# A change to a kernel

A Trainium2 kernel in Tile for eight cores. Each change is traced through the code before it is run; then its result is given, and at the end why.

## The reference

~~~python
import numpy as np
import jax
import jax.numpy as jnp
def _softmax(x, axis=-1):
    return jax.nn.softmax(x, axis=axis)
def _gelu(x):
    return jax.nn.gelu(x, approximate=True)
def _silu(x):
    return jax.nn.silu(x)
def _sigmoid(x):
    return jax.nn.sigmoid(x)
def _layernorm(x, axis=-1, eps=1e-05):
    m = jnp.mean(x, axis=axis, keepdims=True)
    v = jnp.var(x, axis=axis, keepdims=True)
    return (x - m) / jnp.sqrt(v + eps)
def _scatter_add(tgt, idx, src, axis=0):
    return tgt.at[idx].add(src)
def _segment_sum(src, seg, n):
    return jax.ops.segment_sum(src, seg, n)
kernel_name = 'mk_seq_preln_d1_jaxref_r8_70b0e6'
def setup_float32(seed: int=0):
    np.random.seed(seed)
    _w = jnp.asarray
    def _L0_attn_setup():
        import jax, jax.numpy as jnp
        import numpy as np
        B, S, E = (2, 256, 256)
        H = 16
        D = E // H
        def _rope(x):
            s, d = (x.shape[1], x.shape[3])
            pos = jnp.arange(s, dtype=jnp.float32)[:, None]
            theta = jnp.repeat(-jnp.arange(0, d, 2, dtype=jnp.float32) / d, 2)
            theta = jnp.power(10000.0, theta)
            angles = pos * theta[None, :]
            cos = jnp.cos(angles)[None, :, None, :]
            sin = jnp.sin(angles)[None, :, None, :]
            x_shift = jnp.stack((-x[..., 1::2], x[..., ::2]), axis=-1).reshape(x.shape)
            return x * cos + x_shift * sin
        key = jax.random.key(0)
        ks = jax.random.split(key, 9)
        sc = 1.0 / np.sqrt(E)
        return {'x': jax.random.normal(ks[0], (B, S, E), jnp.float32), 'Wq': jax.random.normal(ks[1], (E, E), jnp.float32) * sc, 'bq': jax.random.normal(ks[2], (E,), jnp.float32) * 0.01, 'Wk': jax.random.normal(ks[3], (E, E), jnp.float32) * sc, 'bk': jax.random.normal(ks[4], (E,), jnp.float32) * 0.01, 'Wv': jax.random.normal(ks[5], (E, E), jnp.float32) * sc, 'bv': jax.random.normal(ks[6], (E,), jnp.float32) * 0.01, 'Wo': jax.random.normal(ks[7], (E, E), jnp.float32) * sc, 'bo': jax.random.normal(ks[8], (E,), jnp.float32) * 0.01}
    _L0_attn_in = _L0_attn_setup()
    def _L0_ffn_setup():
        import jax, jax.numpy as jnp
        import numpy as np
        B, S, H, I = (1, 64, 256, 768)
        def _quantized_matmul(x, w, scale):
            wq = w.astype(jnp.float8_e4m3fn).astype(x.dtype)
            y = jnp.einsum('bsi,io->bso', x, wq)
            return y * scale
        key = jax.random.key(0)
        ks = jax.random.split(key, 7)
        return {'x': jax.random.normal(ks[0], (B, S, H), dtype=jnp.float32), 'gate_w': jax.random.normal(ks[1], (H, I), dtype=jnp.float32) * 0.02, 'up_w': jax.random.normal(ks[2], (H, I), dtype=jnp.float32) * 0.02, 'down_w': jax.random.normal(ks[3], (I, H), dtype=jnp.float32) * 0.02, 'gate_scale': jax.random.uniform(ks[4], (I,), dtype=jnp.float32, minval=0.5, maxval=1.5), 'up_scale': jax.random.uniform(ks[5], (I,), dtype=jnp.float32, minval=0.5, maxval=1.5), 'down_scale': jax.random.uniform(ks[6], (H,), dtype=jnp.float32, minval=0.5, maxval=1.5)}
    _L0_ffn_in = _L0_ffn_setup()
    _d = {'L0_attn_x': _L0_attn_in['x'], 'L0_attn_Wq': _L0_attn_in['Wq'], 'L0_attn_bq': _L0_attn_in['bq'], 'L0_attn_Wk': _L0_attn_in['Wk'], 'L0_attn_bk': _L0_attn_in['bk'], 'L0_attn_Wv': _L0_attn_in['Wv'], 'L0_attn_bv': _L0_attn_in['bv'], 'L0_attn_Wo': _L0_attn_in['Wo'], 'L0_attn_bo': _L0_attn_in['bo'], 'L0_ffn_gate_w': _L0_ffn_in['gate_w'], 'L0_ffn_up_w': _L0_ffn_in['up_w'], 'L0_ffn_down_w': _L0_ffn_in['down_w'], 'L0_ffn_gate_scale': _L0_ffn_in['gate_scale'], 'L0_ffn_up_scale': _L0_ffn_in['up_scale'], 'L0_ffn_down_scale': _L0_ffn_in['down_scale']}
    _x0 = _d['L0_attn_x']
    _d['L0_attn_x'] = jax.random.normal(jax.random.fold_in(jax.random.key(0), 1), (1, 1024, 256), dtype=_x0.dtype)
    del _x0
    return _d
def reference_float32(L0_attn_x, L0_attn_Wq, L0_attn_bq, L0_attn_Wk, L0_attn_bk, L0_attn_Wv, L0_attn_bv, L0_attn_Wo, L0_attn_bo, L0_ffn_gate_w, L0_ffn_up_w, L0_ffn_down_w, L0_ffn_gate_scale, L0_ffn_up_scale, L0_ffn_down_scale):
    def _L0_attn_ref(x, Wq, bq, Wk, bk, Wv, bv, Wo, bo):
        import jax, jax.numpy as jnp
        import numpy as np
        B, S, E = (2, 256, 256)
        H = 16
        D = E // H
        def _rope(x):
            s, d = (x.shape[1], x.shape[3])
            pos = jnp.arange(s, dtype=jnp.float32)[:, None]
            theta = jnp.repeat(-jnp.arange(0, d, 2, dtype=jnp.float32) / d, 2)
            theta = jnp.power(10000.0, theta)
            angles = pos * theta[None, :]
            cos = jnp.cos(angles)[None, :, None, :]
            sin = jnp.sin(angles)[None, :, None, :]
            x_shift = jnp.stack((-x[..., 1::2], x[..., ::2]), axis=-1).reshape(x.shape)
            return x * cos + x_shift * sin
        b, s, e = x.shape
        xq = (jnp.einsum('bse,fe->bsf', x, Wq) + bq).reshape(b, s, H, D)
        xk = (jnp.einsum('bse,fe->bsf', x, Wk) + bk).reshape(b, s, H, D)
        xv = (jnp.einsum('bse,fe->bsf', x, Wv) + bv).reshape(b, s, H, D)
        xq = _rope(xq)
        xk = _rope(xk)
        scores = jnp.einsum('bqhd,bkhd->bhqk', xq, xk) / jnp.sqrt(jnp.float32(D))
        causal = jnp.triu(jnp.ones((s, s), bool), k=1)
        scores = jnp.where(causal[None, None], -jnp.inf, scores)
        attn = jax.nn.softmax(scores, axis=-1)
        out = jnp.einsum('bhqk,bkhd->bqhd', attn, xv).reshape(b, s, e)
        return jnp.einsum('bse,fe->bsf', out, Wo) + bo
    def _L0_ffn_ref(x, gate_w, up_w, down_w, gate_scale, up_scale, down_scale):
        import jax, jax.numpy as jnp
        import numpy as np
        B, S, H, I = (1, 64, 256, 768)
        def _quantized_matmul(x, w, scale):
            wq = w.astype(jnp.float8_e4m3fn).astype(x.dtype)
            y = jnp.einsum('bsi,io->bso', x, wq)
            return y * scale
        gate = jax.nn.silu(_quantized_matmul(x, gate_w, gate_scale))
        up = _quantized_matmul(x, up_w, up_scale)
        fuse = gate * up
        return _quantized_matmul(fuse, down_w, down_scale)
    x = L0_attn_x
    x = x + _L0_attn_ref(_layernorm(x, axis=-1), L0_attn_Wq, L0_attn_bq, L0_attn_Wk, L0_attn_bk, L0_attn_Wv, L0_attn_bv, L0_attn_Wo, L0_attn_bo)
    x = x + _L0_ffn_ref(_layernorm(x, axis=-1), L0_ffn_gate_w, L0_ffn_up_w, L0_ffn_down_w, L0_ffn_gate_scale, L0_ffn_up_scale, L0_ffn_down_scale)
    return x
_drawn_inputs = setup_float32
def setup_float32(seed=0):
    import zlib
    import numpy as np
    out = dict(_drawn_inputs(seed))
    spreads = {}
    factors = {'L0_attn_bq': 33.177,
     'L0_attn_bk': 31.291,
     'L0_attn_bv': 5.721,
     'L0_attn_bo': 5.959,
     'L0_ffn_gate_scale': 5.342,
     'L0_ffn_up_scale': 6.194,
     'L0_ffn_down_scale': 6.024}
    for name, (base, spread) in spreads.items():
        noise = np.random.default_rng([zlib.crc32(name.encode()), seed]).standard_normal(out[name].shape)
        drawn = base * np.exp(spread * noise) if base else spread * noise
        out[name] = jnp.asarray(drawn.astype(out[name].dtype))
    for name, factor in factors.items():
        out[name] = (out[name] * factor).astype(out[name].dtype)
    return out
def setup_inputs():
    return {k: jnp.asarray(v).astype(jnp.bfloat16) for k, v in setup_float32(0).items()}
def reference(**inputs):
    out = reference_float32(**{k: v.astype(jnp.float32) for k, v in inputs.items()})
    return jax.tree.map(lambda v: v.astype(jnp.bfloat16), out)
~~~

## The kernel

This version passes the check below.

~~~python
import numpy as np
import ml_dtypes
from contextlib import ExitStack
import concourse.bass as bass
from concourse import mybir
from concourse.libnrt import CoreAddress, get_dma_mask_from_physical, logical_to_physical_core_id
BF = mybir.dt.bfloat16
F32 = mybir.dt.float32
I16 = mybir.dt.int16
ALU = mybir.AluOpType
ACTF = mybir.ActivationFunctionType
NORM2_MAX = 240.0 ** 2
G8 = [list(range(8))]
ALL8 = ("core_a", "core_b", "hbm")
NH, E, FI = 16, 256, 768
def input_shard_spec():
    return {"L0_attn_x": (None, ALL8, None)}
def _const_tables():
    hm = np.zeros((128, 8, 128), np.float32)
    for p in range(128):
        hm[p, p // 16] = 1.0
    d = np.arange(128) % 16
    theta = np.power(10000.0, -(d // 2 * 2).astype(np.float64) / 16.0).astype(np.float32)
    sign = np.where(d % 2 == 0, -1.0, 1.0)
    slot = np.arange(128)
    per = []
    for r in range(8):
        mask = (slot[:, None] <= 8 * np.arange(16)[None, :] + r).astype(np.float64)
        ang = ((128 * r + slot)[None, :].astype(np.float32) * theta[:, None]).astype(np.float64)
        per.append(np.concatenate([np.cos(ang), np.sin(ang) * sign[:, None], mask], axis=1))
    b = lambda a: a.astype(ml_dtypes.bfloat16)
    cen = (np.eye(256) - 1.0 / 256).reshape(2, 128, 256).transpose(1, 0, 2).reshape(128, 512)
    shm = np.where(np.arange(1031)[None, :] - 7 <= 8 * slot[:, None], 0.0, -1e30)
    return b(shm), b(np.concatenate([hm.reshape(128, 1024), cen], axis=1)), b(np.concatenate(per, axis=0))
def kernel(tc, ins, outs):
    nc = tc.nc
    out = outs[0]
    shm_np, hm_np, tab_np = _const_tables()
    shm_d = nc.inline_tensor(shm_np, name="shifted_mask")
    hm_d = nc.inline_tensor(hm_np, name="head_tab")
    tab_d = nc.inline_tensor(tab_np, name="core_tab")
    V, S, P, G, SP = nc.vector, nc.scalar, nc.tensor, nc.gpsimd, nc.sync
    with ExitStack() as st:
        sb = st.enter_context(tc.sbuf_pool(name="sb", bufs=1))
        ps = st.enter_context(tc.psum_pool(name="ps", bufs=1))
        T = lambda shape, dt, name: sb.tile(shape, dt, name=name)
        B = lambda bank, shape, dt, name, off=0: ps.tile(shape, dt, name=name, offset=2048 * bank + off)
        st.enter_context(tc.manual_schedule())
        x_sb = T([128, E], BF, "x_sb"); xs = T([128, 2, E], BF, "xs"); xq_sb = T([128, 2, E], BF, "xq_sb"); bob = T([128, E], BF, "bob")
        tab = T([128, 272], BF, "tab"); ident = T([128, 128], BF, "ident"); hmc = T([128, 1536], BF, "hmc")
        hmx = hmc[:, 0:1024].rearrange("p (h q) -> p h q", h=8)
        cen = hmc[:, 1024:1536].rearrange("p (t e) -> p t e", t=2)
        wk = T([128, 2, E], BF, "wk"); wq = T([128, 2, E], BF, "wq")
        wv = T([128, 2, E], BF, "wv"); wo = T([128, 2, E], BF, "wo")
        brow = T([128, 3, E], BF, "brow"); brs = T([128, 2, E], BF, "brs"); scl = T([128, 384], BF, "scl"); uscol = T([128, 1], BF, "uscol"); usb = T([128, 1], F32, "usb")
        fw = T([128, 768], BF, "fw")
        wt = lambda n: ins[n][:, :].rearrange("(t p) e -> p t e", p=128)
        row = lambda n: ins[n][:].rearrange("(o f) -> o f", o=1)
        V.memset(brow[:], 0.0)
        SP.dma_start(out=x_sb[:], in_=ins["L0_attn_x"][0])
        SP.dma_start(out=bob[:], in_=row("L0_attn_bo").broadcast_to([128, E]))
        S.dma_start(out=wq[:], in_=wt("L0_attn_Wq"))
        S.dma_start(out=wk[:], in_=wt("L0_attn_Wk"))
        for i, b in enumerate(("bq", "bk", "bv")):
            G.dma_start(out=brow[0:1, i, :], in_=row("L0_attn_" + b))
        pid = SP.partition_id()
        S.dma_start(out=wv[:], in_=wt("L0_attn_Wv"))
        SP.dma_start(out=tab[:], in_=tab_d[bass.ds(pid * 128, 128), :])
        SP.dma_start(out=hmc[:], in_=hm_d[:, :])
        SP.dma_start(out=wo[:], in_=wt("L0_attn_Wo"))
        ti = SP.snap(pid * 3 // 4)
        SP.dma_start(out=fw[:, 0:256].rearrange("p (k c) -> p k c", k=2), in_=wt("L0_ffn_gate_w").rearrange("p k (t c) -> t p k c", t=6)[bass.ds(ti, 1)].rearrange("o p k c -> (o p) k c"))
        SP.dma_start(out=fw[:, 256:512].rearrange("p (k c) -> p k c", k=2), in_=wt("L0_ffn_up_w").rearrange("p k (t c) -> t p k c", t=6)[bass.ds(ti, 1)].rearrange("o p k c -> (o p) k c"))
        SP.dma_start(out=fw[:, 512:768], in_=ins["L0_ffn_down_w"][bass.ds(ti * 128, 128), :])
        SP.dma_start(out=scl[:, 0:128], in_=row("L0_ffn_gate_scale")[:, bass.ds(ti * 128, 128)].broadcast_to([128, 128]))
        SP.dma_start(out=uscol[:], in_=ins["L0_ffn_up_scale"][bass.ds(ti * 128, 128)].rearrange("(f o) -> f o", o=1))
        SP.dma_start(out=scl[:, 128:384], in_=row("L0_ffn_down_scale").broadcast_to([128, E]))
        mask = tab[:, 256:272]
        negm = T([128, 1024], BF, "negm")
        dz = T([128, 512], BF, "dz"); V.memset(dz[:], 0.0)
        mhalf = T([128, 1], F32, "mhalf"); V.memset(mhalf[:], -0.5)
        dum = T([128, 1], F32, "dum")
        S.activation(dum[:], mhalf[:], ACTF.Exp)
        onef = T([128, 128], BF, "onef"); V.memset(onef[:], 1.0)
        ones = onef[0:1, :]
        G.affine_select(out=ident[:], in_=onef[:], compare_op=ALU.is_equal, fill=0.0, base=0, pattern=[[-1, 128]], channel_multiplier=1)
        vp = T([128, NH, 17], BF, "vp")
        V.memset(vp[:, :, 16:17], 1.0)
        Pt = [T([128, 8, 128], BF, "P%d" % R) for R in range(8)]
        V.memset(Pt[4][:, :, 0:64], 0.0)
        V.memset(brs[:], 0.0)
        for R in (1, 2, 3):
            V.memset(Pt[R][:, :, 0:16 * R], 0.0)
        dmy = B(7, [128, 512], F32, "dmy")
        def spin(n, w=512, d=None):
            for _ in range(n):
                P.matmul((d or dmy)[:, 0:w], lhsT=dz[:, 0:128], rhs=dz[:, 0:w], start=True, stop=True)
        def ln_stats(src, nm):
            stt = T([128, 6], F32, nm + "s"); mv = T([128, 2], F32, nm + "mv")
            ve = T([128, 1], F32, nm + "ve"); rs = T([128, 1], F32, nm + "rs")
            V.bn_stats(stt[:], src)
            V.bn_aggr(mv[:], stt[:])
            V.tensor_scalar(ve[:], mv[:, 1:2], 1e-5, None, ALU.add)
            G.tensor_tensor(rs[:], ve[:], mhalf[:], ALU.pow)
            return mv, rs
        def ln_apply(dst, src, st_):
            V.tensor_scalar(dst, src, st_[0][:, 0:1], st_[1][:], ALU.subtract, ALU.mult)
        swp = lambda ap: ap.rearrange("p (i s) -> p i s", s=2)[:, :, ::-1]
        def w_transpose(p, w, t):
            for k in range(2):
                P.transpose(p[:, k, :], w[:, t, k * 128:(k + 1) * 128], ident[:])
        def bias_mm(p, bi, half):
            for s in range(2):
                P.matmul(p[:, s, :], lhsT=(brs if s else brow)[:, bi, half * 128:half * 128 + 128], rhs=onef[:], start=(s == 0), stop=False, skip_group_check=True)
        def proj(p, wT, half):
            for s in range(2):
                for k in range(2):
                    P.matmul(p[:, s, :], lhsT=wT[half][s][:, k, :], rhs=xnT[:, k, :], start=False, stop=(k == 1), skip_group_check=True)
        kg = [T([128, 8, 128], BF, "kg%d" % i) for i in range(2)]
        qg = [T([128, 128], BF, "qg%d" % i) for i in range(2)]
        vg = T([128, 8, NH * 17], BF, "vg")
        gug = T([128, 8, 512], BF, "gug"); o1g = T([128, 8, 256], BF, "o1g"); dng = T([128, 8, E], BF, "dng")
        ng = T([128, 8, 32], BF, "ng")
        ccm = tc.collective(replica_groups=G8, shared_outs=[xq_sb[:], kg[0][0:64], kg[0][64:128], qg[0][:], qg[1][:], kg[1][:], vg[:], ng[:], gug[:], o1g[:], dng[:]], sems=9)
        cc = ccm.__enter__()
        sems = cc.sems
        arriving = {}
        def bcast(i, dst, src, **kw):
            inc, dsts = arriving.get(i, (0, []))
            arriving[i] = (inc + cc.remote_dma_broadcast_einops(dst, src, remote_sem=sems[i], **kw), dsts + [dst])
        def acquire(i):
            cc.wait_inc(sems[i], arriving[i][0], acquire=arriving[i][1])
        wTs = {n: [[T([128, 2, 128], BF, "%sT%d%d" % (n, t, s)) for s in range(2)] for t in range(2)] for n in ("wq", "wk")}
        def evac_half(n, t, p):
            S.copy(wTs[n][t][0][:], p[:])
            S.copy(wTs[n][t][1][:].rearrange("p k (i s) -> p k i s", s=2), p[:].rearrange("p k (i s) -> p k i s", s=2)[:, :, :, ::-1])
        spin(5)
        stk = ln_stats(x_sb[:], "lnk")
        xn = T([128, E], BF, "xn"); xnT = T([128, 2, 128], BF, "xnT")
        for R in (7, 6):
            G.memset(Pt[R][:, :, 0:16 * R], 0.0)
        ln_apply(xn[:], x_sb[:], stk)
        V.tensor_copy(brs[0:1].rearrange("p k (i s) -> p (k i) s", s=2), swp(brow[0:1, 0:2, :].rearrange("p k f -> p (k f)")))
        pwT = [B(i, [128, 2, 128], BF, "pw%d" % i) for i in range(4)]
        wl = (("wq", 0, wq), ("wk", 0, wk), ("wq", 1, wq), ("wk", 1, wk))
        def w_prep(i):
            n, t, w = wl[i]
            w_transpose(pwT[i], w, t)
            evac_half(n, t, pwT[i])
        w_prep(0)
        spin(1, 256)
        w_prep(1)
        w_prep(2)
        pq = [B(4, [128, 2, 128], F32, "pq0"), B(0, [128, 2, 128], F32, "pq1")]
        pk = [B(5, [128, 2, 128], F32, "pk0"), B(1, [128, 2, 128], F32, "pk1")]
        xp = B(6, [128, 2, 128], BF, "xp")
        for k in range(2):
            P.transpose(xp[:, k, :], xn[:, k * 128:(k + 1) * 128], ident[:])
        sxb = T([128, 1], F32, "sxb"); mxb = T([128, 1], F32, "mxb")
        V.scalar_tensor_tensor(xs[:, 0, :], x_sb[:], 1.0, bob[:], ALU.mult, ALU.add, accum_out=sxb[:])
        V.tensor_copy(xnT[:], xp[:])
        V.tensor_scalar(mxb[:], sxb[:], 1.0 / E, None, ALU.mult)
        V.tensor_scalar(xs[:, 1, :], xs[:, 0, :], mxb[:], None, ALU.subtract)
        bcast(0, xq_sb[:].rearrange("p t e -> p (t e)"), xs[:].rearrange("p t e -> p (t e)"), rearrange="R (c S) f -> S (R c) f", sizes={"c": 16, "S": 8})
        fe = T([128, 768], BF, "fe"); fq = T([128, 768], BF, "fq")
        w_prep(3)
        bias_mm(pq[0], 0, 0)
        bias_mm(pk[0], 1, 0)
        kT = [T([128, 128], BF, "kT%d" % i) for i in range(2)]
        qs = [T([128, 8, 16], BF, "qs%d" % i) for i in range(2)]
        t_ = {}
        def rmul(p, nm):
            t_[nm] = T([128, 2, 128], BF, "r" + nm)
            V.tensor_tensor(t_[nm][:], p[:], tab[:, 0:256].rearrange("p (s q) -> p s q", s=2), ALU.mult)
        def radd(dst, nm):
            r = (lambda ap: ap.rearrange("p (c s) -> p c s", s=8)) if nm[0] == "q" else (lambda ap: ap)
            V.tensor_tensor(dst, r(t_[nm][:, 0, :]), r(t_[nm][:, 1, :]), ALU.add)
        A2A = dict(rearrange="R p (S c) -> S p (R c)", sizes={"S": 8, "c": 16})
        qbd = [[T([128, 4, 128], BF, "qbd%d%d" % (i, g)) for g in range(2)] for i in range(2)]
        def expand(half):
            for hg in range(2):
                V.tensor_tensor(qbd[half][hg][:], qg[half][:].unsqueeze(1).broadcast_to([128, 4, 128]), hmx[:, 4 * hg:4 * hg + 4, :], ALU.mult)
        proj(pq[0], wTs["wq"], 0)
        rmul(pq[0], "q0")
        proj(pk[0], wTs["wk"], 0)
        rmul(pk[0], "k0")
        radd(qs[0][:].rearrange("p s c -> p c s"), "q0")
        radd(kT[0][:], "k0")
        bcast(1, qg[0][:], qs[0][:].rearrange("p s c -> p (s c)"), **A2A)
        for i, rows in enumerate((slice(0, 64), slice(64, 128))):
            bcast(2 + i, kg[0][rows], kT[0][rows, :], repeat="R p f -> S p R f")
        wvT = T([128, 2, E], BF, "wvT"); woT = T([128, 2, E], BF, "woT"); woc = T([128, 2, E], BF, "woc")
        pwv = B(6, [128, 2, 2, 128], BF, "pwv")
        for t in range(2):
            w_transpose(pwv[:, t], wv, t)
        S.copy(wvT[:].rearrange("p k (t f) -> p t k f", t=2), pwv[:])
        bias_mm(pq[1], 0, 1)
        bias_mm(pk[1], 1, 1)
        proj(pq[1], wTs["wq"], 1)
        rmul(pq[1], "q1")
        proj(pk[1], wTs["wk"], 1)
        rmul(pk[1], "k1")
        acquire(1)
        expand(0)
        pwo = B(2, [128, 2, 2, 128], BF, "pwo"); pwc = B(6, [128, 2, E], F32, "pwc")
        for t in range(2):
            w_transpose(pwo[:, t], wo, t)
        S.copy(woT[:].rearrange("p k (t f) -> p t k f", t=2), pwo[:])
        pv = B(7, [128, E], F32, "pv")
        P.matmul(pv[:], lhsT=onef[:], rhs=brow[:, 2, :], start=True, stop=False)
        for k in range(2):
            P.matmul(pv[:], lhsT=xnT[:, k, :], rhs=wvT[:, k, :], start=False, stop=(k == 1))
        for k in range(2):
            for t in range(2):
                P.matmul(pwc[:, k, :], lhsT=wo[:, t, k * 128:(k + 1) * 128], rhs=cen[:, t, :], start=(t == 0), stop=(t == 1))
        S.copy(vp[:, :, 0:16], pv[:].rearrange("p (h d) -> p h d", d=16))
        S.copy(woc[:], pwc[:])
        G.memset(Pt[5][:, :, 0:80], 0.0)
        bcast(0, vg[:], vp[:].rearrange("p h d -> p (h d)"), repeat="R p f -> S p R f")
        radd(qs[1][:].rearrange("p s c -> p c s"), "q1")
        radd(kT[1][:], "k1")
        bcast(7, qg[1][:], qs[1][:].rearrange("p s c -> p (s c)"), **A2A)
        bcast(4, kg[1][:], kT[1][:], repeat="R p f -> S p R f")
        nrm = T([128, 32], BF, "nrm"); sq = [T([128, 128], BF, "sq%d" % i) for i in range(4)]
        for i, v in enumerate((kT[0][:], kT[1][:], qs[0][:].rearrange("p s c -> p (s c)"), qs[1][:].rearrange("p s c -> p (s c)"))):
            G.tensor_tensor(sq[i][:], v, v, ALU.mult)
        V.tensor_scalar(fe[:].bitcast(I16), fw[:].bitcast(I16), 0x7F80, None, ALU.bitwise_and)
        V.tensor_scalar(fe[:], fe[:], 2.0 ** -6, 24.0, ALU.max, ALU.mult)
        G.tensor_copy(usb[:], uscol[:])
        xbc = xq_sb[:, 1, :]
        def x_bo(p):
            P.matmul(p, lhsT=ident[:], rhs=xq_sb[:, 0, :], start=True, stop=True)
        po = [B(6, [128, 8, 17], F32, "po0"), None]
        def po_zero(half):
            P.matmul(po[half][:].rearrange("p h d -> p (h d)"), lhsT=dz[:, 0:128], rhs=dz[:, 0:136], start=True, stop=True)
        f2 = lambda t: t[:, 0:256].rearrange("p (k c) -> p k c", k=2)
        round_ops = [
            lambda: V.tensor_tensor(fw[:], fw[:], fe[:], ALU.add),
            lambda: (G.tensor_tensor(fw[:, 0:256], fw[:, 0:256], fe[:, 0:256], ALU.subtract),
                     G.tensor_tensor(fq[:, 256:512], fw[:, 256:512], fe[:, 256:512], ALU.subtract),
                     G.tensor_tensor(fw[:, 512:768], fw[:, 512:768], fe[:, 512:768], ALU.subtract)),
            lambda: V.tensor_tensor(f2(fq), f2(fw), scl[:, 0:128].unsqueeze(1).broadcast_to([128, 2, 128]), ALU.mult),
            lambda: V.scalar_tensor_tensor(fq[:, 512:768], fw[:, 512:768], usb[:], scl[:, 128:384], ALU.mult, ALU.mult),
        ]
        chunks = [(0, c) for c in ((4,), (0,), (1, 7), (2, 6), (3, 5))] + [(1, c) for c in ((0,), (1, 7), (2, 6), (3, 5), (4,))]
        SLB = (4, 2, 0)
        wocT = T([128, 2, 128], BF, "wocT"); o1w = T([128, 256], BF, "o1w")
        def woc_transposed():
            pt = B(7, [128, 2, 128], F32, "pwocT")
            for k in range(2):
                for t in range(2):
                    P.matmul(pt[:, k, :], lhsT=cen[:, t, k * 128:(k + 1) * 128], rhs=wo[:, t, 128:256], start=(t == 0), stop=(t == 1))
            V.tensor_copy(wocT[:], pt[:])
        def o1_weights():
            pt = B(7, [128, 256], F32, "po1w")
            for u in range(2):
                for k in range(2):
                    P.matmul(pt[:, u * 128:u * 128 + 128], lhsT=wocT[:, k, :], rhs=fq[:, u * 256 + k * 128:u * 256 + (k + 1) * 128], start=(k == 0), stop=(k == 1))
            V.tensor_copy(o1w[:], pt[:])
        sviews = {}
        def smm(c):
            half, Rs = chunks[c]
            one = Rs == (4,)
            Sp = B(SLB[c % 3], [128, 2, 256 if one else 512], F32, "S%d" % c)
            off = 0
            views = []
            for R in Rs:
                w = 128 - 16 * R
                for hg in range(2):
                    P.matmul(Sp[:, hg, off:off + 4 * w].rearrange("p (h q) -> p h q", h=4), lhsT=kg[half][:, R, :],
                             rhs=qbd[half][hg][:, :, 16 * R:], start=c != 9 or hg == 0, stop=True, skip_group_check=c == 9)
                for hg in range(2 if c == 9 else 0):
                    P.matmul(Sp[:, hg, off:off + 4 * w].rearrange("p (h q) -> p h q", h=4)[:, :, 0:16], lhsT=ident[:], rhs=mneg[:], start=False, stop=True, skip_group_check=True)
                views.append((R, Sp[:, :, off:off + 4 * w].rearrange("p g (h q) -> p g h q", h=4)))
                off += 4 * w
            sviews[c] = views
        def smm_split(c, hg):
            R, rows = chunks[c][1][0], slice(0, 128 if hg else 64)
            w = 128 - 16 * R
            Sp = B(SLB[c] + hg, [128, 4, w], F32, "S%d%d" % (c, hg))
            P.matmul(Sp[:], lhsT=kg[0][rows, R, :], rhs=qbd[0][hg][rows, :, 16 * R:], start=True, stop=True)
            sviews[c, hg] = Sp
        def exps_split(c, hg):
            R = chunks[c][1][0]
            S.activation(Pt[R][:, 4 * hg:4 * hg + 4, 16 * R:], sviews[c, hg][:], ACTF.Exp, scale=0.25)
        def exps(c):
            for R, v in sviews[c]:
                S.activation(Pt[R][:, :, 16 * R:].rearrange("p (g h) q -> p g h q", g=2), v, ACTF.Exp, scale=0.25)
        def masks(c):
            for R in chunks[c][1]:
                dg = Pt[R][:, :, 16 * R:16 * R + 16]
                V.tensor_tensor(dg, dg, mask.unsqueeze(1).broadcast_to([128, 8, 16]), ALU.mult)
        def scores(c):
            smm(c); exps(c); masks(c)
        def pvs(c):
            half, Rs = chunks[c]
            for R in Rs:
                for h in range(8):
                    P.matmul(po[half][:, h, :], lhsT=Pt[R][:, h, :], rhs=vg[:, R, (half * 8 + h) * 17:(half * 8 + h + 1) * 17],
                             start=False, stop=True, skip_group_check=True)
        oT = T([128, 2, 128], BF, "oT")
        def safe_attention():
            sm = T([128, 1024], F32, "sm"); pb = T([128, 1024], BF, "pb"); pbT = T([128, 8, 128], BF, "pbT")
            rm = T([128, 1], F32, "rm"); nb = T([128, 1], F32, "nb")
            for half in range(2):
                pof = pgb[3][:, 0:136].rearrange("p (h d) -> p h d", h=8)
                P.matmul(pgb[3][:, 0:136], lhsT=dz[:, 0:128], rhs=dz[:, 0:136], start=True, stop=True)
                for h in range(8):
                    for b in range(2):
                        P.matmul(pgb[1 + b][:], lhsT=qbd[half][h // 4][:, h % 4, :],
                                 rhs=kg[half][:, 4 * b:4 * b + 4, :].rearrange("p r k -> p (r k)"), start=True, stop=True)
                    for b in range(2):
                        V.tensor_tensor(sm[:, 512 * b:512 * b + 512], pgb[1 + b][:], negm[:, 512 * b:512 * b + 512], ALU.add)
                    V.tensor_reduce(rm[:], sm[:], mybir.AxisListType.X, ALU.max)
                    V.tensor_scalar(nb[:], rm[:], -0.25, None, ALU.mult)
                    S.activation(pb[:], sm[:], ACTF.Exp, bias=nb[:], scale=0.25)
                    ptf = pgb[0][:].bitcast(BF).rearrange("p (r k) -> p r k", r=8)
                    for R in range(8):
                        P.transpose(ptf[:, R, :], pb[:, 128 * R:128 * R + 128], ident[:])
                    V.tensor_copy(pbT[:], ptf)
                    for R in range(8):
                        P.matmul(pof[:, h, :], lhsT=pbT[:, R, :], rhs=vg[:, R, (half * 8 + h) * 17:(half * 8 + h + 1) * 17],
                                 start=False, stop=True, skip_group_check=True)
                rd = T([128, 8], F32, "rdf%d" % half); on = T([128, 8, 16], BF, "onf%d" % half)
                V.reciprocal(rd[:], pof[:, :, 16])
                V.tensor_tensor(on[:], pof[:, :, 0:16], rd[:].unsqueeze(2).broadcast_to([128, 8, 16]), ALU.mult)
                opf = pgb[0][:, 0:64].bitcast(BF)
                P.transpose(opf, on[:].rearrange("p h d -> p (h d)"), ident[:])
                V.tensor_copy(oT[:, half, :], opf)
            for i in (None, 0, 1):
                if i != 1:
                    x1c(i)
                x1cc(i)
                x1(0, i)
                x1(1, i)
            h_copy()
            for g in range(4):
                gu_base(g)
                gu_o1(g)
            stats()
        def normalise(half):
            rd = T([128, 8], F32, "rd%d" % half); on = T([128, 8, 16], BF, "on%d" % half)
            V.reciprocal(rd[:], po[half][:, :, 16])
            V.tensor_tensor(on[:], po[half][:, :, 0:16], rd[:].unsqueeze(2).broadcast_to([128, 8, 16]), ALU.mult)
            return on
        def o_transpose(half, on):
            P.transpose(op[half], on[:].rearrange("p h d -> p (h d)"), ident[:])
            V.tensor_copy(oT[:, half, :], op[half])
        mneg = T([128, 4, 16], BF, "mneg")
        acquire(2)
        smm_split(0, 0)
        smm_split(1, 0)
        exps_split(0, 0)
        exps_split(1, 0)
        acquire(3)
        smm_split(0, 1)
        smm_split(1, 1)
        exps_split(0, 1)
        exps_split(1, 1)
        po_zero(0)
        smm(2)
        woc_transposed()
        masks(0)
        round_ops[0]()
        masks(1)
        round_ops[1]()
        smm(3)
        exps(2)
        pn = B(7, [128, 32], F32, "pn")
        for i in range(4):
            P.matmul(pn[:, 8 * i:8 * i + 8], lhsT=sq[i][:], rhs=hmx[:, :, 0], start=True, stop=True)
        V.tensor_copy(nrm[:], pn[:])
        bcast(5, ng[:], nrm[:], repeat="R p f -> S p R f")
        acquire(7)
        expand(1)
        V.memset(negm[0:1, 0:1], 0.0)
        SP.dma_start(out=negm[:], in_=shm_d[:, bass.ds(7 - pid, 1024)])
        acquire(0)
        pvs(0)
        smm(4)
        exps(3)
        masks(2)
        round_ops[2]()
        bcast(6, gug[:], fq[:, 0:512], repeat="R p f -> S p R f")
        pvs(1)
        acquire(4)
        smm(5)
        exps(4)
        o1_weights()
        bcast(6, o1g[:], o1w[:], repeat="R p f -> S p R f")
        pvs(2)
        smm(6)
        exps(5)
        masks(3)
        acquire(5)
        nm = T([128, 32], BF, "nm"); nmx = T([16, 2], F32, "nmx"); okf = T([16, 1], BF, "okf"); thr = T([16, 1], F32, "thr")
        flag = T([1, 1], mybir.dt.int32, "flag")
        V.memset(thr[:], NORM2_MAX)
        G.tensor_scalar(mneg[:], mask.unsqueeze(1).broadcast_to([128, 4, 16]), 1.0, 1e30, ALU.subtract, ALU.mult)
        V.tensor_reduce(nm[:], ng[:].rearrange("p r c -> p c r"), mybir.AxisListType.X, ALU.max)
        round_ops[3]()
        bcast(8, dng[:], fq[:, 512:768], repeat="R p f -> S p R f")
        exps(6)
        ptn = B(7, [16, 2, 128], BF, "ptn")
        for i in range(2):
            P.transpose(ptn[:, i, :], nm[:, 16 * i:16 * i + 16], ident[:])
        masks(4)
        V.tensor_reduce(nmx[:], ptn[:], mybir.AxisListType.X, ALU.max)
        V.scalar_tensor_tensor(okf[:], nmx[:, 0:1], nmx[:, 1:2], thr[:], ALU.mult, ALU.is_le)
        masks(5)
        masks(6)
        pvs(3)
        smm(7)
        exps(7)
        pvs(4)
        pfl = B(7, [1, 1], F32, "pfl")
        P.matmul(pfl[:], lhsT=okf[:], rhs=onef[0:16, 0:1], start=True, stop=True)
        V.tensor_copy(flag[:], pfl[:])
        on0 = normalise(0)
        smm(8)
        exps(8)
        smm(9)
        po[1] = B(7, [128, 8, 17], F32, "po1")
        po_zero(1)
        t6 = B(6, [128, 512], F32, "t6")
        op = [t6[:, 256:320].bitcast(BF), t6[:, 320:384].bitcast(BF)]
        pvs(5)
        pvs(6)
        masks(7)
        o_transpose(0, on0)
        acquire(6)
        acquire(8)
        ccm.__exit__(None, None, None)
        yg = T([128, 8, E], BF, "yg")
        cc2 = st.enter_context(tc.collective(replica_groups=G8, shared_outs=[yg[:]], sems=3))
        exps(9)
        pcc = B(3, [128, 512], F32, "pcc")
        pc = B(5, [128, 2, 128], F32, "pc")
        pw = [t6[:, 0:128], None]
        def x1c(half):
            for k in range(2):
                cols = slice(k * 128, k * 128 + 128)
                if half is None:
                    P.matmul(pc[:, k, :], lhsT=xq_sb[:, 1, cols], rhs=ident[:], start=k == 0, stop=True, skip_group_check=True)
                else:
                    P.matmul(pc[:, k, :], lhsT=woc[:, half, cols], rhs=oT[:, half, :], start=False, stop=True, skip_group_check=True)
        def x1cc(half):
            if half is None:
                P.matmul(pcc[:, 0:256], lhsT=ident[:], rhs=xq_sb[:, 1, :], start=True, stop=True, skip_group_check=True)
            else:
                P.matmul(pcc[:, 0:256], lhsT=oT[:, half, :], rhs=woc[:, half, :], start=False, stop=True, skip_group_check=True)
        def x1(c, half):
            cols = slice(c * 128, c * 128 + 128)
            if half is None:
                P.matmul(pw[c], lhsT=ident[:], rhs=xq_sb[:, 0, cols], start=True, stop=True, skip_group_check=True)
            else:
                P.matmul(pw[c], lhsT=oT[:, half, :], rhs=woT[:, half, cols], start=False, stop=True, skip_group_check=True)
        hT = T([128, 2, 128], BF, "hT")
        slots = (slice(0, 1), slice(2, 4), slice(4, 7, 2), slice(7, 8))
        width = (1, 2, 2, 1)
        tbank = (2, 0, 1, 4)
        pgb = [B(bank, [128, 512], F32, "pgu%d" % g) for g, bank in enumerate(tbank)]
        pgu = [pgb[g][:, 0:256 * n].rearrange("p (u n c) -> p u n c", u=2, n=n) for g, n in enumerate(width)]
        sq2 = T([128, 257], BF, "sq2"); ve2 = T([128, 1], F32, "ve2"); rs2 = T([128, 1], F32, "rs2")
        def h_copy():
            for k in range(2):
                V.tensor_copy(hT[:, k, :], pc[:, k, :])
        def gu_base(g):
            for k in range(2):
                for u in range(2):
                    P.matmul(pgu[g][:, u], lhsT=hT[:, k, :], rhs=gug[:, slots[g], u * 256 + k * 128:u * 256 + (k + 1) * 128], start=(k == 0 and u == 0), stop=True, skip_group_check=True)
        def gu_o1(g):
            for u in range(2):
                P.matmul(pgu[g][:, u], lhsT=oT[:, 1, :], rhs=o1g[:, slots[g], u * 128:u * 128 + 128], start=False, stop=True, skip_group_check=True)
        def stats():
            S.activation(sq2[:], pcc[:, 0:257], ACTF.Square, scale=1.0 / 16, accum_out=ve2[:])
            G.tensor_tensor(rs2[:], ve2[:], mhalf[:], ALU.pow)
        V.memset(pcc[:, 256:257], (256 * 1e-5) ** 0.5)
        x1c(None)
        pvs(7)
        masks(8)
        x1c(0)
        pvs(8)
        h_copy()
        pvs(9)
        on1 = normalise(1)
        S.activation(dum[:], mhalf[:], ACTF.Silu)
        gu_base(0)
        gu_base(1)
        o_transpose(1, on1)
        x1cc(None)
        x1cc(0)
        gu_base(3)
        x1cc(1)
        stats()
        gu_o1(0)
        gu_o1(1)
        gu_base(2)
        gu_o1(2)
        gu_o1(3)
        pw[1] = B(7, [128, 128], F32, "pwb")[:]
        for c in range(2):
            for i in (None, 0, 1):
                x1(c, i)
        fl = nc.values_load(flag[:], engines=[mybir.EngineType.PE, mybir.EngineType.Activation, mybir.EngineType.DVE, mybir.EngineType.Pool], min_val=0, max_val=16)
        y = T([128, E], BF, "y")
        def ffn(x):
            sgs, pfs = [], []
            for g, n in enumerate(width):
                sg = T([128, n, 128], F32, "sg%d" % g + x); f = T([128, n, 128], BF, "f%d" % g + x)
                S.activation(sg[:], pgu[g][:, 0], ACTF.Silu, scale=rs2[:])
                V.scalar_tensor_tensor(f[:], pgu[g][:, 1], rs2[:], sg[:], ALU.mult, ALU.mult)
                sgs.append(f)
            def f_transpose(g):
                n = width[g]
                pf = pgb[g][:, 0:64 * n].bitcast(BF).rearrange("p (n c) -> p n c", n=n); fT = T([128, n, 128], BF, "fT%d" % g + x)
                for t in range(n):
                    P.transpose(pf[:, t, :], sgs[g][:, t, :], ident[:])
                (S.copy if g < 3 else V.tensor_copy)(fT[:], pf)
                pfs.append(fT)
            def down(g):
                wd = dng[:, slots[g], :]
                for t in range(width[g]):
                    for c in range(2):
                        P.matmul(pw[c], lhsT=pfs[g][:, t, :], rhs=wd[:, t, 128 * c:128 + 128 * c], start=False, stop=True, skip_group_check=True)
            f_transpose(0)
            f_transpose(1)
            f_transpose(2)
            down(0)
            f_transpose(3)
            down(1)
            down(2)
            down(3)
            V.tensor_copy(y[:, 0:128], pw[0])
            S.copy(y[:, 128:256], pw[1])
        with tc.If(fl < 16, preferred_fallthrough_block=False) as cmp:
            safe_attention()
            ffn("s")
        with cmp.Else():
            ffn("f")
        cut = (0, 48, 96, 128)
        eng = mybir.EngineType
        for arm in tc.SwitchCoreId([eng.Pool, eng.SP], n=512):
            rank = arm.logical % 8
            phys = [logical_to_physical_core_id(arm.logical - rank + r, arm.node_id_4) for r in range(8)]
            if rank:
                to = CoreAddress.from_physical(phys[0])
                for a in range(3):
                    rows = slice(cut[a], cut[a + 1])
                    cc2.remote_dma(yg[rows, rank, :], y[rows, :], remote_sem=cc2.sems[a], pid=to.pnc, routing_id=to.rid,
                                   dma_engine_mask=get_dma_mask_from_physical(phys[rank], phys[0]))
            else:
                cc2.wait_entry_barrier(synchronizes=[yg[:]])
                own = out[0].rearrange("(j r) e -> j r e", r=8)
                SP.dma_start(out=own[:, 0, :], in_=y[:])
                n = sum(get_dma_mask_from_physical(p, phys[0]).bit_count() for p in phys[1:])
                for a in range(3):
                    rows = slice(cut[a], cut[a + 1])
                    cc2.wait_inc(cc2.sems[a], n, acquire=[yg[rows]])
                    SP.dma_start(out=own[rows, 1:8, :], in_=yg[rows, 1:8, :])
~~~

## The check

Each version is built for the chip and then run in the instruction-level simulator with its race detector on. The run must end, and the outputs must be finite and agree with the reference within bounds. A version can fail by a data race, a semaphore race, a deadlock, NaN or inf, wrong values, a read of memory that it has not written, or a refusal by the build. The simulator fills memory that was never written with NaN and refuses most reads of bytes that still belong to an earlier tile. Tile gives a tile its slot at its first write; tiles of one tag take their slots in the order in which the code first writes them, while other ready work may be reordered; a deadlock over slots is found when the kernel is built.

## Change 1, to the kernel above

~~~diff
--- before.py
+++ after.py
@@ -331,13 +331,15 @@
                 if i != 1:
                     x1c(i)
                 x1cc(i)
-                x1(0, i)
-                x1(1, i)
+                x1(i)
             h_copy()
             for g in range(4):
                 gu_base(g)
                 gu_o1(g)
+            for g in range(3):
+                u_copy(g)
             stats()
+            x1_scaled()
         def normalise(half):
             rd = T([128, 8], F32, "rd%d" % half); on = T([128, 8, 16], BF, "on%d" % half)
             V.reciprocal(rd[:], po[half][:, :, 16])
@@ -359,13 +361,16 @@
         exps_split(1, 1)
         po_zero(0)
         smm(2)
-        woc_transposed()
+        exps(2)
         masks(0)
         round_ops[0]()
+        round_ops[1]()
+        woc_transposed()
+        smm(3)
+        exps(3)
         masks(1)
-        round_ops[1]()
-        smm(3)
-        exps(2)
+        smm(4)
+        exps(4)
         pn = B(7, [128, 32], F32, "pn")
         for i in range(4):
             P.matmul(pn[:, 8 * i:8 * i + 8], lhsT=sq[i][:], rhs=hmx[:, :, 0], start=True, stop=True)
@@ -373,61 +378,56 @@
         bcast(5, ng[:], nrm[:], repeat="R p f -> S p R f")
         acquire(7)
         expand(1)
-        V.memset(negm[0:1, 0:1], 0.0)
-        SP.dma_start(out=negm[:], in_=shm_d[:, bass.ds(7 - pid, 1024)])
-        acquire(0)
-        pvs(0)
-        smm(4)
-        exps(3)
         masks(2)
         round_ops[2]()
         bcast(6, gug[:], fq[:, 0:512], repeat="R p f -> S p R f")
-        pvs(1)
+        acquire(0)
+        pvs(0)
         acquire(4)
         smm(5)
-        exps(4)
+        exps(5)
+        pvs(1)
+        smm(6)
+        exps(6)
+        pvs(2)
+        masks(3)
         o1_weights()
         bcast(6, o1g[:], o1w[:], repeat="R p f -> S p R f")
-        pvs(2)
-        smm(6)
-        exps(5)
-        masks(3)
         acquire(5)
         nm = T([128, 32], BF, "nm"); nmx = T([16, 2], F32, "nmx"); okf = T([16, 1], BF, "okf"); thr = T([16, 1], F32, "thr")
         flag = T([1, 1], mybir.dt.int32, "flag")
         V.memset(thr[:], NORM2_MAX)
         G.tensor_scalar(mneg[:], mask.unsqueeze(1).broadcast_to([128, 4, 16]), 1.0, 1e30, ALU.subtract, ALU.mult)
         V.tensor_reduce(nm[:], ng[:].rearrange("p r c -> p c r"), mybir.AxisListType.X, ALU.max)
+        masks(4)
         round_ops[3]()
         bcast(8, dng[:], fq[:, 512:768], repeat="R p f -> S p R f")
-        exps(6)
+        smm(7)
+        exps(7)
         ptn = B(7, [16, 2, 128], BF, "ptn")
         for i in range(2):
             P.transpose(ptn[:, i, :], nm[:, 16 * i:16 * i + 16], ident[:])
-        masks(4)
+        pvs(3)
         V.tensor_reduce(nmx[:], ptn[:], mybir.AxisListType.X, ALU.max)
         V.scalar_tensor_tensor(okf[:], nmx[:, 0:1], nmx[:, 1:2], thr[:], ALU.mult, ALU.is_le)
-        masks(5)
-        masks(6)
-        pvs(3)
-        smm(7)
-        exps(7)
         pvs(4)
+        smm(8)
+        exps(8)
         pfl = B(7, [1, 1], F32, "pfl")
         P.matmul(pfl[:], lhsT=okf[:], rhs=onef[0:16, 0:1], start=True, stop=True)
+        masks(5)
         V.tensor_copy(flag[:], pfl[:])
         on0 = normalise(0)
-        smm(8)
-        exps(8)
         smm(9)
+        masks(6)
         po[1] = B(7, [128, 8, 17], F32, "po1")
         po_zero(1)
         t6 = B(6, [128, 512], F32, "t6")
         op = [t6[:, 256:320].bitcast(BF), t6[:, 320:384].bitcast(BF)]
         pvs(5)
+        o_transpose(0, on0)
         pvs(6)
         masks(7)
-        o_transpose(0, on0)
         acquire(6)
         acquire(8)
         ccm.__exit__(None, None, None)
@@ -435,7 +435,8 @@
         cc2 = st.enter_context(tc.collective(replica_groups=G8, shared_outs=[yg[:]], sems=3))
         exps(9)
         pcc = B(3, [128, 512], F32, "pcc")
-        pc = B(5, [128, 2, 128], F32, "pc")
+        b5 = B(5, [128, 512], F32, "b5")
+        pc = b5[:, 0:256].rearrange("p (k c) -> p k c", k=2)
         pw = [t6[:, 0:128], None]
         def x1c(half):
             for k in range(2):
@@ -449,22 +450,27 @@
                 P.matmul(pcc[:, 0:256], lhsT=ident[:], rhs=xq_sb[:, 1, :], start=True, stop=True, skip_group_check=True)
             else:
                 P.matmul(pcc[:, 0:256], lhsT=oT[:, half, :], rhs=woc[:, half, :], start=False, stop=True, skip_group_check=True)
-        def x1(c, half):
-            cols = slice(c * 128, c * 128 + 128)
-            if half is None:
-                P.matmul(pw[c], lhsT=ident[:], rhs=xq_sb[:, 0, cols], start=True, stop=True, skip_group_check=True)
-            else:
-                P.matmul(pw[c], lhsT=oT[:, half, :], rhs=woT[:, half, cols], start=False, stop=True, skip_group_check=True)
+        def x1(half):
+            lhsT, rhs = (ident[:], xq_sb[:, 0, :]) if half is None else (oT[:, half, :], woT[:, half, :])
+            P.matmul(b5[:, 256:512], lhsT=lhsT, rhs=rhs, start=False, stop=True, skip_group_check=True)
         hT = T([128, 2, 128], BF, "hT")
-        slots = (slice(0, 1), slice(2, 4), slice(4, 7, 2), slice(7, 8))
-        width = (1, 2, 2, 1)
+        slots = (slice(0, 3, 2), slice(3, 5), slice(6, 7), slice(7, 8))
+        width = (2, 2, 1, 1)
         tbank = (2, 0, 1, 4)
         pgb = [B(bank, [128, 512], F32, "pgu%d" % g) for g, bank in enumerate(tbank)]
         pgu = [pgb[g][:, 0:256 * n].rearrange("p (u n c) -> p u n c", u=2, n=n) for g, n in enumerate(width)]
         sq2 = T([128, 257], BF, "sq2"); ve2 = T([128, 1], F32, "ve2"); rs2 = T([128, 1], F32, "rs2")
+        us = [T([128, n, 128], BF, "us%d" % g) for g, n in enumerate(width)]
+        xd = T([128, E], BF, "xd")
+        def u_copy(g):
+            V.tensor_copy(us[g][:], pgu[g][:, 1])
+        def x1_scaled():
+            V.tensor_scalar(xd[:], b5[:, 256:512], rs2[:], ve2[:], ALU.mult, ALU.mult)
+        def y_start():
+            for c in range(2):
+                P.matmul(pw[c], lhsT=ident[:], rhs=xd[:, 128 * c:128 * c + 128], start=True, stop=True, skip_group_check=True)
         def h_copy():
-            for k in range(2):
-                V.tensor_copy(hT[:, k, :], pc[:, k, :])
+            V.tensor_copy(hT[:], pc)
         def gu_base(g):
             for k in range(2):
                 for u in range(2):
@@ -477,52 +483,63 @@
             G.tensor_tensor(rs2[:], ve2[:], mhalf[:], ALU.pow)
         V.memset(pcc[:, 256:257], (256 * 1e-5) ** 0.5)
         x1c(None)
+        x1c(0)
+        h_copy()
         pvs(7)
         masks(8)
-        x1c(0)
+        V.memset(negm[0:1, 0:1], 0.0)
+        SP.dma_start(out=negm[:], in_=shm_d[:, bass.ds(7 - pid, 1024)])
+        gu_base(0)
         pvs(8)
-        h_copy()
         pvs(9)
         on1 = normalise(1)
         S.activation(dum[:], mhalf[:], ACTF.Silu)
-        gu_base(0)
         gu_base(1)
+        x1cc(None)
         o_transpose(1, on1)
-        x1cc(None)
         x1cc(0)
-        gu_base(3)
+        gu_base(2)
         x1cc(1)
         stats()
         gu_o1(0)
+        u_copy(0)
         gu_o1(1)
-        gu_base(2)
+        u_copy(1)
         gu_o1(2)
+        u_copy(2)
+        for i in (None, 0, 1):
+            x1(i)
+        x1_scaled()
+        gu_base(3)
         gu_o1(3)
         pw[1] = B(7, [128, 128], F32, "pwb")[:]
-        for c in range(2):
-            for i in (None, 0, 1):
-                x1(c, i)
         fl = nc.values_load(flag[:], engines=[mybir.EngineType.PE, mybir.EngineType.Activation, mybir.EngineType.DVE, mybir.EngineType.Pool], min_val=0, max_val=16)
         y = T([128, E], BF, "y")
         def ffn(x):
             sgs, pfs = [], []
-            for g, n in enumerate(width):
-                sg = T([128, n, 128], F32, "sg%d" % g + x); f = T([128, n, 128], BF, "f%d" % g + x)
+            def act(g):
+                sg = T([128, width[g], 128], BF, "sg%d" % g + x); f = T([128, width[g], 128], BF, "f%d" % g + x)
                 S.activation(sg[:], pgu[g][:, 0], ACTF.Silu, scale=rs2[:])
-                V.scalar_tensor_tensor(f[:], pgu[g][:, 1], rs2[:], sg[:], ALU.mult, ALU.mult)
+                V.tensor_tensor(f[:], us[g][:], sg[:], ALU.mult)
                 sgs.append(f)
             def f_transpose(g):
                 n = width[g]
                 pf = pgb[g][:, 0:64 * n].bitcast(BF).rearrange("p (n c) -> p n c", n=n); fT = T([128, n, 128], BF, "fT%d" % g + x)
                 for t in range(n):
                     P.transpose(pf[:, t, :], sgs[g][:, t, :], ident[:])
-                (S.copy if g < 3 else V.tensor_copy)(fT[:], pf)
+                (V.tensor_copy if g % 2 else S.copy)(fT[:], pf)
                 pfs.append(fT)
             def down(g):
                 wd = dng[:, slots[g], :]
                 for t in range(width[g]):
                     for c in range(2):
                         P.matmul(pw[c], lhsT=pfs[g][:, t, :], rhs=wd[:, t, 128 * c:128 + 128 * c], start=False, stop=True, skip_group_check=True)
+            y_start()
+            act(0)
+            u_copy(3)
+            act(1)
+            act(2)
+            act(3)
             f_transpose(0)
             f_transpose(1)
             f_transpose(2)
@@ -531,8 +548,8 @@
             down(1)
             down(2)
             down(3)
-            V.tensor_copy(y[:, 0:128], pw[0])
-            S.copy(y[:, 128:256], pw[1])
+            V.tensor_scalar(y[:, 0:128], pw[0], rs2[:], None, ALU.mult)
+            S.activation(y[:, 128:256], pw[1], ACTF.Copy, scale=rs2[:])
         with tc.If(fl < 16, preferred_fallthrough_block=False) as cmp:
             safe_attention()
             ffn("s")
~~~

### Trace

1. Hunks in order.
 - `safe_attention`: the calls `x1(0, i)`, `x1(1, i)` become `x1(i)`; `u_copy(0..2)` and `x1_scaled()` are added.
 - Score pipeline: `smm`, `exps`, `masks`, `pvs`, `round_ops`, `woc_transposed`, `o1_weights` and `acquire(0)` are reordered. This touches banks 0-7, and the tiles `Pt[0..7]`.
 - `o_transpose(0, on0)` moves ahead of `pvs(6)` (bank 6).
 - `b5` takes all of bank 5; `pc` is its columns 0:256 and x1 its columns 256:512.
 - `slots`/`width` are regrouped as (2,2,1,1); `us`, `xd`, `u_copy`, `x1_scaled`, `y_start` are new; `h_copy` is one op.
 - Tail: the `negm` load moves later and the `gu` order changes. `ffn` defers `rs2` to the end, and `pw[0]`, `pw[1]` are first started in `y_start`.

2. Score banks. `SLB = (4, 2, 0)` gives chunks 0,3,6 banks 4-5, chunks 1,4,7 banks 2-3 and chunks 2,5,8 banks 0-1. Chunk 9 is [128,2,256] F32 = 2048 B, so it is bank 4 only. Does each `smm(c)` follow the `exps` of chunk c-3?
 - `smm(3)` follows `exps_split(0, 1)`, `smm(4)` follows `exps_split(1, 1)`, and `smm(5)` follows `exps(2)`.
 - `smm(6)` follows `exps(3)`, `smm(7)` follows `exps(4)`, `smm(8)` follows `exps(5)`, and `smm(9)` follows `exps(6)`.
 All hold, so there is no slot cycle here.

3. After `dmy`, bank 7 goes `pv`, `pwocT`, `pn`, `po1w`, `ptn`, `pfl`, `po1`, `pwb`. Each reader (`V.tensor_copy(wocT...)`, `nrm`, `o1w`, `nmx`, `flag`, `normalise(1)`) is written before the next tile's first matmul. The okf chain needs `ptn`, and PE issues those transposes before `pvs(3)` and before the `pfl` matmul. Nothing circular appears.

4. Arrivals. `acquire(0)` still precedes `pvs(0)`, the first reader of `vg`. `acquire(4)` and `acquire(7)` with `expand(1)` precede `smm(5)`, the first half-1 chunk. Both bcasts on index 6 precede `acquire(6)`. `o1_weights` reads `fq[:, 0:512]`, written by `round_ops[1]` and `[2]`, both earlier. These hold.

5. The probability tiles. `Pt = [T([128, 8, 128], BF, "P%d" % R) for R in range(8)]` is outside the diff. There are eight tiles indexed by R only, in a pool with `bufs=1`, so both halves share them. The chunk list by index is: 0 = (0,(4)), 1 = (0,(0)), 2 = (0,(1,7)), 3 = (0,(2,6)), 4 = (0,(3,5)), 5 = (1,(0)), 6 = (1,(1,7)), 7 = (1,(2,6)), 8 = (1,(3,5)), 9 = (1,(4)). Chunk c+4 therefore overwrites the tiles of chunk c for c = 1..4, and chunk 9 those of chunk 0. Question: does each `pvs(c)` still precede `exps(c+4)`?

6. Before the change the order was `pvs(1)`, ..., `pvs(2)`, `smm(6)`, `exps(5)`, ..., `exps(6)`, ..., `pvs(3)`, `smm(7)`, `exps(7)`. Each read came first. After the change the text reads `pvs(0)`, `acquire(4)`, `smm(5)`, `exps(5)`, `pvs(1)`, `smm(6)`, `exps(6)`, `pvs(2)`.
 - First case: `exps(5)` runs `S.activation(Pt[0][:, :, 0:]..., Exp)` with half-1 scores over all 128 columns and 8 heads. Then `pvs(1)` uses `lhsT=Pt[0][:, h, :]` with `vg[:, 0, h*17:(h+1)*17]` into `po[0]`. The masked half-0 probabilities of R=0 are gone.
 - Middle: `exps(6)` overwrites `Pt[1]` and `Pt[7]` before `pvs(2)` reads them.
 - Next: `smm(7)`, `exps(7)` overwrite `Pt[2]` and `Pt[6]` before `pvs(3)`.
 - Last: `pvs(4)` (R=3,5) comes before `exps(8)`, which is right, and `pvs(0)` is far ahead of `exps(9)`.
 So five of eight R blocks are wrong for heads 0-7.

7. Race or deadlock instead? The accesses go through tile handles in code order. The read in `pvs(1)` becomes a true dependency on `exps(5)`, and the write in `exps(5)` is ordered after the `masks(1)` accesses. PE issues `smm(5)` before `pvs(1)`, so ACT can finish `exps(5)` and PE then proceeds. Ordered, with no cycle: the wrong data is read deterministically.

8. The masks as well: `masks(5)` comes only after the `pfl` matmul, so `pvs(1)` reads an unmasked diagonal. `masks(6)` and `masks(7)` are likewise after `pvs(2)` and `pvs(3)`. Future keys leak into heads 0-7.

9. Could the safe path hide it? `safe_attention` recomputes `oT` from `kg` and `qbd`. It runs only if `fl < 16`, that is if some head's largest q-norm² times largest k-norm² exceeds 57600. With a layernormed input, weights scaled by 1/16 and biases of about 0.33, a 16-wide head has norm² around 18, with maxima of some tens. The product stays in the low thousands, so the Else arm runs and uses the bad `oT[:, 0]`.

10. Is the error finite and visible? The exponents are bounded as before, so nothing overflows, and the denominator column 16 comes from the same wrong `Pt`. Heads 0-7 get other heads' attention weights, plus non-causal terms. That feeds `x1c(0)`, `x1cc(0)` and `x1(0)`, hence both the residual and the FFN. This is far above bf16 rounding.

11. Bank 5. `x1(None)` uses `start=False` on columns 256:512. The earlier `x1c(None)` with `start=k == 0` clears the bits of the whole 2 KiB bank, as the Trainium skill's PSUM page states, and `x1c` sets only columns 0:256. The first x1 matmul therefore overwrites and the later two add. In the safe arm `x1c(None)` clears again first. Sound.

12. FFN algebra. `xd = x1*rs2*ve2 = x1*sqrt(ve2)`, and the final multiply by `rs2` returns x1. `us*silu(g*rs2)` omits one `rs2`, which the final multiply supplies. The slots 0,2,3,4,6,7 cover `ti` 0..5, since pid*3//4 is 0,0,1,2,3,3,4,5. Group widths of 2 fill 512 F32 columns, exactly one bank. `us[3]` is written by `u_copy(3)` inside each arm before f(3). `y_start` starts both `pw` regions before `down`. No fault here.

13. Weighing. The only fault found is certain on every schedule: half-1 exponentials replace half-0 ones in `Pt[0]`, `Pt[1]`, `Pt[7]`, `Pt[2]`, `Pt[6]` before their PV matmuls. The forecast is a completed run with finite outputs that disagree with the reference.

Verdict before the run: it gives wrong values (chance of passing: 3 in 100).

### Result

The version gave wrong values.

~~~text
AssertionError: relative error 1.752473e-01 > 2e-2
assert 0.17524726870900673 < 0.02
~~~

## Trying a fix

Step 6 found this fault: `exps(5)`, `exps(6)` and `exps(7)` replace half-0 `Pt` tiles before `pvs(1)`, `pvs(2)` and `pvs(3)` read them. The resulting wrong heads 0-7 give the message's relative error 0.1752 against the bound 0.02.

~~~diff
--- before.py
+++ after.py
@@ -386,9 +386,9 @@
         acquire(4)
         smm(5)
+        pvs(1)
         exps(5)
-        pvs(1)
         smm(6)
+        pvs(2)
         exps(6)
-        pvs(2)
         masks(3)
         o1_weights()
@@ -404,9 +404,9 @@
         bcast(8, dng[:], fq[:, 512:768], repeat="R p f -> S p R f")
         smm(7)
+        pvs(3)
         exps(7)
         ptn = B(7, [16, 2, 128], BF, "ptn")
         for i in range(2):
             P.transpose(ptn[:, i, :], nm[:, 16 * i:16 * i + 16], ident[:])
-        pvs(3)
         V.tensor_reduce(nmx[:], ptn[:], mybir.AxisListType.X, ALU.max)
         V.scalar_tensor_tensor(okf[:], nmx[:, 0:1], nmx[:, 1:2], thr[:], ALU.mult, ALU.is_le)
~~~

Each `pvs(c)` for c = 1 to 4 now precedes `exps(c+4)` and still follows `masks(c)`. The score banks keep their order, and ACT waits only for PE work already issued, so no cycle appears. No memory is added. The remaining risk is a tail fault hidden by the wrong values, or bf16 rounding in `us`, `sg` and `xd`; bank 5, the grouped slots and the deferred `rs2` recount correctly, so passing is likely. Chance of passing: 91 in 100.

The patched version passed the check.

The pass confirms that keeping each half-0 read of `Pt` ahead of its overwrite cures the fault; the patched version was not run on a chip. It gives up letting `exps(5)`, `exps(6)` and `exps(7)` run ahead of those reads, and keeps the rest of the change. Separate `Pt` tiles for the second half, zeroed alike, would be another place to mend. The hunks were tested together, so none is proven alone.

## Why change 1 failed

The rule comes from the code: `Pt` is one tile per R, `"P%d" % R`, shared by both halves of heads, so `pvs(c)` must read it before a later `exps` of the same R writes it. The kernel before the change kept that order by running `pvs(1)`, `pvs(2)` and `pvs(3)` ahead of those exponentials. A chip executing the failing order would compute the same wrong attention (not run).

The trace in hindsight. The forecast was right, by the right cause. Steps 5 and 6 decided it, and both hold on a recount.

Step 9 rested on an estimate, "low thousands" against 57600. The result makes the Else arm likely, because `safe_attention` rewrites both halves of `oT` from `kg` and `qbd`. The lines for the later score banks, bank 5, the FFN and the slots, which steps 2, 11 and 12 closed, also stand in the patched version. Its pass supports them in the simulator, though the safe arm's share only if that arm ran. The unmasked diagonals of step 8 belong to the same fault, and the patch removes them without moving any `masks` call.

To carry over. When a software pipeline is reordered and two passes share tiles indexed only by block, list for each tile its last read in the first pass and its first write in the second; dependency tracking orders the accesses as written and does not restore the intended order.
